# A change to a kernel

A Trainium2 kernel in raw Bass. Each change is traced through the code before it is run; then its result is given, and at the end why.

## The inputs

The reference program's inputs, by name, type and shape:

~~~text
x: float32 [128, 64, 256]
adj: int32 [128, 64, 64]
L0_gnn_W_proj: float32 [256, 256]
L0_gnn_W_att: float32 [8, 64]
L0_gnn_b_att: float32 [8]
L1_gnn_attn_w: float32 [3, 512]
L1_gnn_attn_b: float32 [3]
L1_gnn_W1: float32 [3, 256, 1024]
L1_gnn_b1: float32 [3, 1024]
L1_gnn_W2: float32 [3, 1024, 256]
L1_gnn_b2: float32 [3, 256]
L1_gnn_g1: float32 [3, 256]
L1_gnn_beta1: float32 [3, 256]
L1_gnn_g2: float32 [3, 256]
L1_gnn_beta2: float32 [3, 256]
~~~

## The kernel

This version passes the check below. Parts that the changes do not touch are left out, as marked.

~~~python
from contextlib import ExitStack
import concourse.bass as bass
from concourse import mybir
F32 = mybir.dt.float32
F32R = mybir.dt.float32r
I32 = mybir.dt.int32
ALU = mybir.AluOpType
ACT = mybir.ActivationFunctionType
AX = mybir.AxisListType.X
P = 128
NEG = -1e30
SLOPE = 0.2
EPS = 1e-5
def at_least(eng, sem, value):
    if not isinstance(value, int) or value > 0:
        eng.wait_ge(sem, value)
def pause(eng, sem, value, own):
    if not isinstance(value, int) or value > 0:
        eng.wait_ge(sem, value)
        eng.sem_inc(own, 1)
class Steps:
    def __init__(self, eng, sem, per):
        self.eng, self.sem, self.per, self.base, self.k = eng, sem, per, 0, 0
    def unit(self, n):
        assert self.k in (0, self.per), self.k
        self.base, self.k = n * self.per, 0
    def resume(self, n, k):
        assert self.k in (k, self.per), self.k
        self.base, self.k = n * self.per, k
    def done(self, instruction):
        self.k += 1
        instruction.then_inc(self.sem, 1)
    def wait(self):
        self.eng.wait_ge(self.sem, self.base + self.k)
def graph_net(nc, x, adj, w_proj, w_att, b_att, attn_w, attn_b, w1, b1, w2, b2, g1, beta1, g2, beta2, out):
    B, N, D = x.shape
    H, K2 = w_att.shape
    HK = K2 // 2
    L, _, F = w1.shape
    NT = B * N // P
    GPT = P // N
    KD = D // P
    CF = F // P
    TG = 4
    NG = NT // TG
    TOK = TG * P
    QG = 4
    LAPS = NG // QG
    SLOTS = L * QG
    WC = D + 2 * H
    HC = HK + 1
    HP = H // 2
    RING = 2
# ... lines 54 to 56 left out
    res_d = nc.dram_tensor("first_block_out", (P, NT, D), F32, kind="Internal").ap()
    act_d = nc.dram_tensor("second_block_in", (P, NT, D), F32, kind="Internal").ap()
    def row(ap, n):
        return ap.rearrange("(a n) -> a n", a=1).broadcast_to([P, n])
    ctx = ExitStack()
    with ctx:
        def sb(name, shape, dt=F32, where=None):
            return (where or ctx).enter_context(nc.sbuf_tensor(name, shape, dt))
        def sem(name):
            return ctx.enter_context(nc.semaphore(name))
        bank = [ctx.enter_context(nc.psum_tensor(f"bank{i}", [P, 512], F32)) for i in range(6)]
        heads2 = ctx.enter_context(nc.psum_tensor("bank6_7", [P, 2, 512], F32))
        bank += [heads2[:, 0, :], heads2[:, 1, :]]
        ident = sb("ident", [P, P])
        node_of = sb("node_of", [P, N])
        same_graph = sb("same_graph", [P, P])
        minus_half = sb("minus_half", [P, TG])
        w1_hi, w1_lo = (sb(n, [P, L, KD, F], F32R) for n in ("w1_hi", "w1_lo"))
        w2_hi, w2_lo = (sb(n, [P, L, CF, D], F32R) for n in ("w2_hi", "w2_lo"))
        b1_col = sb("b1_col", [P, L, CF])
        g1_row = sb("g1_row", [P, L, D])
        att_row = sb("att_row", [P, L, 2, D])
        attb_row = sb("attb_row", [P, L])
        first = ExitStack()
        with first:
            wcat = sb("wcat", [P, KD, WC], where=first)
            batt_row = sb("batt_row", [P, H], where=first)
            b1_raw = sb("b1_raw", [P, L, CF], where=first)
            g1_col, beta1_col = (sb(n, [P, L, KD], where=first) for n in ("g1_col", "beta1_col"))
            raw = sb("raw_weights", [P, L, KD * F], where=first)
            s_w1 = [sem(f"w1_loaded{l}") for l in range(L)]
            s_w2, s_ready = sem("w2_loaded"), sem("w2_seen")
            s_col, s_rows, s_cat, s_batt = sem("columns_loaded"), sem("rows_loaded"), sem("wcat_loaded"), sem("batt_loaded")
            s_fill, s_const, s_same = sem("consts_filled"), sem("consts_made"), sem("same_graph_made")
            s_su = sem("wcat_steps")
            s_bias, s_b1 = sem("bias_products"), sem("bias_kept")
            s_whi, s_wlo, s_w2lo = sem("weight_hi"), sem("w1_lo_made"), sem("w2_lo_made")
            W1P, W2P = KD * F // 4, L * CF * D // (NT - 16)
            XR = 16
            xin = sb("xin", [P, XR, D], where=first)
            adjin = sb("adjin", [P, XR, N], I32, where=first)
            hrelu = sb("hrelu", [P, 2, D], where=first)
            hT = sb("hT", [P, 2, D], where=first)
            xh = sb("xh", [P, 4, H, HC], where=first)
            xh_other = sb("xh_other", [P, 4, HP, HC], where=first)
            src_hi, src_lo = (sb(n, [P, 4, H], F32R, where=first) for n in ("src_hi", "src_lo"))
            a_dst = sb("a_dst", [P, 4, H], where=first)
            dst_diag = sb("dst_diag", [P, 2, H, N], where=first)
            no_edge = sb("no_edge", [P, 2, N], F32R, where=first)
            ident_r = sb("ident_r", [P, P], F32R, where=first)
# ... lines 107 to 122 left out
            q_st = sem("first_stored")
            q_zero = sem("first_filled")
            q_mv, q_rs, q_nmr, q_h = sem("q_mean_var"), sem("q_rstd"), sem("q_shift"), sem("q_h")
            q_tr, q_hT = sem("q_h_turned"), sem("q_hT_kept")
            q_xp, q_xh, q_asd, q_diag = sem("q_proj"), sem("q_xh"), sem("q_src_dst"), sem("q_diag")
            q_bc, q_d, q_e = sem("q_masked_spread"), sem("q_shifted"), sem("q_weights")
            q_cp, q_identr, q_xs, q_own_pe = sem("q_scores_kept"), sem("q_ident_r"), sem("q_xh_other"), sem("q_tensor_paused")
            q_wt, q_ev, q_ag = sem("q_weights_T"), sem("q_weights_T_kept"), sem("q_heads")
            q_res, q_mean, q_act = sem("q_res"), sem("q_mean"), sem("q_act")
            blk = first.enter_context(nc.Block())
            HEAD, LAG = 16, 10
            FIRST_PART = 2
            assert W2P * (NT - HEAD) == L * CF * D
            def steps(eng, step):
                for tau in range(HEAD):
                    step(tau, tau)
                with eng.Fori(HEAD // 4, NT // 4) as i:
                    for t in range(4):
                        step(i * 4 + t, t)
                for tau in range(NT, NT + LAG):
                    step(tau, tau)
            def has(T):
                return not isinstance(T, int) or 0 <= T < NT
            def splits_w1(tau):
                return isinstance(tau, int) and FIRST_PART <= tau < FIRST_PART + 4 * L
            def splits_w2(tau):
                return not isinstance(tau, int)
            def raw_part(tau):
                return raw[:].rearrange("p l f -> p (l f)").rearrange("p (n d) -> p n d", d=W2P)[:, tau - HEAD, :]
            def w2_part(w, tau):
                return w.rearrange("p l c d -> p (l c d)").rearrange("p (n d) -> p n d", d=W2P)[:, tau - HEAD, :]
            def counted(S):
                return not isinstance(S, int) or 0 <= S < NT + 9
            @blk.sync
            def _(sp):
                def load_group(g, part):
                    pause(sp, q_ld, 32 * g, q_own_sp)
                    sp.dma_start(xin[:, part * 4:part * 4 + 4, :], x_v[:, bass.ts(g, 4), :]).then_inc(q_ld, 16)
                    sp.dma_start(adjin[:, part * 4:part * 4 + 4, :], adj_v[:, bass.ts(g, 4), :]).then_inc(q_ld, 16)
                def store_group(g, half):
                    pause(sp, q_res, 4 * g + 4, q_own_sp)
                    pause(sp, q_act, 4 * g + 4, q_own_sp)
                    pause(sp, q_st, 32 * g, q_own_sp)
                    sp.dma_start(res_d[:, bass.ts(g, 4), :], x_res[:, half * 4:half * 4 + 4, :]).then_inc(q_st, 16)
                    sp.dma_start(act_d[:, bass.ts(g, 4), :], x_act[:, half * 4:half * 4 + 4, :]).then_inc(q_st, 16)
                with nc.allow_non_contiguous_dma(reason="small columns, broadcast rows"):
                    for k in range(KD):
                        sp.dma_start(wcat[:, k, 0:D], w_proj[k * P:(k + 1) * P, :]).then_inc(s_cat, 16)
                    for i in range(2):
                        sp.dma_start(watt_row[:, i], w_att[:, i * HK:(i + 1) * HK].rearrange("(a h) k -> a h k", a=1)
                                     .broadcast_to([P, H, HK])).then_inc(s_cat, 16)
                    sp.dma_start(beta1_col[:], beta1.rearrange("l (c p) -> p l c", p=P)).then_inc(s_col, 16)
                    sp.dma_start(b1_raw[:], b1.rearrange("l (c p) -> p l c", p=P)).then_inc(s_col, 16)
                    sp.dma_start(g1_col[:], g1.rearrange("l (c p) -> p l c", p=P)).then_inc(s_col, 16)
                    load_group(0, 0)
                    sp.dma_start(batt_row[:], row(b_att, H)).then_inc(s_batt, 16)
                    for g in range(1, 4):
                        load_group(g, g)
                    sp.dma_start(g1_row[:].rearrange("p l d -> p (l d)"),
                                 row(g1.rearrange("l d -> (l d)"), L * D)).then_inc(s_rows, 16)
                    sp.dma_start(att_row[:].rearrange("p l a d -> p (l a d)"),
                                 row(attn_w.rearrange("l d -> (l d)"), L * 2 * D)).then_inc(s_rows, 16)
                    sp.dma_start(attb_row[:], row(attn_b, L)).then_inc(s_rows, 16)
                def exchange(T, r):
                    pause(sp, q_xh, T + 1, q_own_sp)
                    pause(sp, q_ag, T - 3, q_own_sp)
                    pause(sp, q_xs, 32 * T, q_own_sp)
                    sp.dma_start(xh_other[0:N, r % 4], xh[N:P, r % 4, 0:HP]).then_inc(q_xs, 16)
                    sp.dma_start(xh_other[N:P, r % 4], xh[0:N, r % 4, HP:H]).then_inc(q_xs, 16)
                def step(tau, t, m):
                    if has(tau - 4):
                        exchange(tau - 4, t - 4)
                    if t % 4 == 3 and (not isinstance(tau, int) or 4 <= m + 2 < NG):
                        pause(sp, q_res, (m - 1) * 4, q_own_sp)
                        load_group(m + 2, (t // 4 + 2) % 4)
                    if t % 4 == 1 and (not isinstance(tau, int) or 0 <= m - 3 < NG):
                        store_group(m - 3, (t // 4 - 3) % 2)
                for tau in range(16):
                    step(tau, tau, tau // 4)
                with sp.Fori(1, NT // 16 - 1) as i:
                    for t in range(16):
                        step(i * 16 + t, t, i * 4 + t // 4)
                for tau in range(NT - 16, NT + LAG):
                    step(tau, tau, tau // 4)
                for g in range((NT + LAG - 2) // 4 - 2, NG):
                    store_group(g, g % 2)
                sp.wait_ge(q_st, 32 * NG)
            @blk.tensor
            def _(pe):
                def step(tau, t):
                    if isinstance(tau, int) and tau < 2 * L:
# ... lines 214 to 217 left out
                        for c in range(half * CF // 2, (half + 1) * CF // 2):
                            for k in range(KD):
                                mm = pe.matmul(bank[7][:, H * HC + l * CF + c:H * HC + l * CF + c + 1],
                                               raw[:, l, k * F + c * P:k * F + (c + 1) * P], beta1_col[:, l, k:k + 1],
                                               start=(k == 0), stop=(k == KD - 1))
                        mm.then_inc(s_bias, 1)
                    T, r = tau - 2, (t - 2)
                    if has(T):
# ... lines 226 to 229 left out
                        for k in range(KD):
                            mm = pe.transpose(bank[r % 2][:, k * P:(k + 1) * P], hrelu[:, r % 2, k * P:(k + 1) * P], ident[:])
                        mm.then_inc(q_tr, 1)
                    T, r = tau - 8, (t - 8)
                    if has(T):
# ... lines 235 to 239 left out
                        for p in range(HP):
                            for e in range(2):
                                for g in range(GPT):
                                    rows = slice(e * N, (e + 1) * N)
                                    value = xh[rows, r % 4, e * HP + p, :] if e == g else xh_other[rows, r % 4, p, :]
                                    mm = pe.matmul(heads2[g * N:(g + 1) * N, e, p * P:p * P + HC],
                                                   weights_T[rows, r % 2, p, g * N:(g + 1) * N], value, start=True, stop=True)
                        mm.then_inc(q_ag, 1)
                    T, r = tau - 7, (t - 7)
                    if has(T):
                        pe.wait_ge(q_e, T + 1)
                        at_least(pe, q_ev, T)
                        for p in range(HP):
                            mm = pe.transpose(bank[5][:, p * P:(p + 1) * P], weights[:, p].rearrange("p e j -> p (e j)"), ident[:])
                        mm.then_inc(q_wt, 1)
                    T, r = tau - 3, (t - 3)
                    if has(T):
                        if isinstance(T, int) and T == 0:
                            pe.wait_ge(s_su, 2 * KD * 2)
                        pe.wait_ge(q_hT, T + 1)
                        at_least(pe, q_xh, T - 1)
                        at_least(pe, q_asd, 3 * (T - 1))
                        for k in range(KD):
                            mm = pe.matmul(bank[2 + r % 2][:, 0:WC], hT[:, r % 2, k * P:(k + 1) * P], wcat[:, k, :],
                                           start=(k == 0), stop=(k == KD - 1))
                        mm.then_inc(q_xp, 1)
                    T, r = tau - 5, (t - 5)
                    if has(T):
# ... lines 268 to 272 left out
                        S = bank[4][:].rearrange("p (h j) -> p h j", h=H)
# ... lines 274 to 278 left out
                        pe.matmul(bank[4][:], same_graph[:], dst_diag[:, r % 2].rearrange("p h j -> p (h j)"),
                                  start=False, stop=True).then_inc(q_bc, 1)
                steps(pe, step)
            @blk.scalar
            def _(act):
                act.wait_ge(s_cat, 16 * (KD + 2))
                for l in range(L):
                    act.dma_start(raw[:, l].rearrange("p (c f) -> p c f", c=KD),
                                  w1[l].rearrange("(c p) f -> p c f", p=P)).then_inc(s_w1[l], 16)
                def step(tau, t):
                    w1_part = tau - FIRST_PART
                    if splits_w1(tau):
                        l, q = w1_part // 4, w1_part % 4
                        if w1_part == 0:
                            act.wait_ge(s_col, 48)
                        act.wait_ge(s_bias, 2 * (l + 1))
                        act.activation(w1_hi[:, l].rearrange("p c f -> p (c f)")[:, q * W1P:(q + 1) * W1P],
                                       raw[:, l, q * W1P:(q + 1) * W1P], ACT.Copy,
                                       scale=g1_col[:, l, q // 2:q // 2 + 1]).then_inc(s_whi, 1)
                    if splits_w2(tau):
                        act.copy(w2_part(w2_hi, tau), raw_part(tau)).then_inc(s_whi, 1)
                    T, r = tau - 2, (t - 2)
                    if has(T):
                        act.wait_ge(q_tr, T + 1)
                        at_least(act, q_xp, T - 1)
                        act.copy(hT[:, r % 2, :], bank[r % 2][:, 0:D]).then_inc(q_hT, 1)
                    T, r = tau - 1, (t - 1)
                    if has(T):
                        act.wait_ge(q_nmr, T + 1)
                        at_least(act, q_tr, T - 1)
                        act.activation(hrelu[:, r % 2, :], xin[:, T % XR, :], ACT.Relu,
                                       bias=nmr[:, r % 4, 0:1], scale=rstd[:, r % 4, 0:1]).then_inc(q_h, 1)
                    T, r = tau - 4, (t - 4)
                    if has(T):
                        act.wait_ge(q_xp, T + 1)
                        at_least(act, q_ag, T - 3)
                        at_least(act, q_xs, 32 * (T - 3))
                        if isinstance(T, int) and T == 0:
                            act.wait_ge(q_zero, 1)
                        act.copy(xh[:, r % 4, :, 0:HK], bank[2 + r % 2][:, 0:D].rearrange("p (h k) -> p h k", h=H)).then_inc(q_xh, 1)
                    T, r = tau - 7, (t - 7)
                    if has(T):
                        act.wait_ge(q_wt, T + 1)
                        at_least(act, q_ag, T - 1)
                        act.copy(weights_T[:, r % 2].rearrange("p h i -> p (h i)"), bank[5][:]).then_inc(q_ev, 1)
                    T, r = tau - 10, (t - 10)
                    if has(T):
                        act.wait_ge(q_nmr, T + 10)
                        if r % 4 == 0:
                            at_least(act, q_st, 8 * (T - 4))
                        act.activation(x_act[:, T % 8, :],
                                       x_res[:, T % 8, :], ACT.Relu,
                                       bias=nmr[:, (r + 1) % 4, 1:2], scale=rstd[:, (r + 1) % 4, 1:2]).then_inc(q_act, 1)
                    T = tau - 5
                    if has(T):
                        act.wait_ge(q_bc, T + 1)
                        at_least(act, q_vs, 2 * T - 1)
                        act.copy(scored[:].rearrange("p h j -> p (h j)"), bank[4][:]).then_inc(q_cp, 1)
                    T, r = tau - 6, (t - 6)
                    if has(T):
                        act.wait_ge(q_d, T + 1)
                        at_least(act, q_wt, T)
                        act.activation(weights[:].rearrange("p h e j -> p e h j"),
                                       shifted[:].rearrange("p (e h) j -> p e h j", e=2), ACT.Exp).then_inc(q_e, 1)
                    if isinstance(tau, int) and tau == HEAD - 1:
                        act.wait_ge(s_w2, 16 * L)
                        act.sem_inc(s_ready, 1)
                steps(act, step)
            @blk.gpsimd
            def _(pool):
                pool.memset(ident[:], 0.0).then_inc(s_fill, 1)
                pool.memset(node_of[:], 0.0).then_inc(s_fill, 1)
                pool.memset(minus_half[:], -0.5).then_inc(s_const, 1)
                pool.wait_ge(s_fill, 2)
                pool.affine_select(out=ident[:], in_=ident[:], compare_op=ALU.not_equal, fill=1.0, base=0,
                                   pattern=[[-1, P]], channel_multiplier=1).then_inc(s_const, 1)
                pool.affine_select(out=node_of[:], in_=node_of[:], compare_op=ALU.not_equal, fill=1.0, base=0,
                                   pattern=[[-1, N]], channel_multiplier=1).then_inc(s_fill, 1)
                pool.wait_ge(s_fill, 3)
                pool.affine_select(out=node_of[:], in_=node_of[:], compare_op=ALU.not_equal, fill=1.0, base=-N,
                                   pattern=[[-1, N]], channel_multiplier=1).then_inc(s_const, 1)
                pool.wait_ge(s_const, 3)
                def step(tau, t):
                    S, r = tau - 1, (t - 1)
                    if counted(S):
                        pool.wait_ge(q_mv, S + 1)
                        at_least(pool, q_act, S - 12)
                        pool.tensor_tensor(rstd[:, r % 4, :], vare[:, r % 4, :], minus_half[:, 0:2], ALU.pow).then_inc(q_rs, 1)
                        pool.wait_ge(q_rs, S + 1)
                        pool.tensor_tensor(nmr[:, r % 4, :], neg[:, r % 4, :], rstd[:, r % 4, :], ALU.mult).then_inc(q_nmr, 1)
                    if splits_w2(tau):
                        pool.wait_ge(s_whi, 4 * L + 1 + (tau - HEAD))
                        pool.tensor_tensor(w2_part(w2_lo, tau), raw_part(tau),
                                           w2_part(w2_hi, tau).bitcast(F32), ALU.subtract).then_inc(s_w2lo, 1)
                    if splits_w1(tau) and (tau - FIRST_PART) % 4 == 3:
                        l = (tau - FIRST_PART) // 4
                        pool.wait_ge(s_wlo, 4 * (l + 1))
                        pool.dma_start(raw[:, l].rearrange("p (c d) -> p c d", c=CF),
                                       w2[l].rearrange("(c p) d -> p c d", p=P)).then_inc(s_w2, 16)
                    T, r = tau - 8, (t - 8)
                    if has(T):
                        pool.wait_ge(q_vh, 2 * T + 2)
                        if r % 4 == 0:
                            at_least(pool, q_st, 8 * (T - 4))
                        pool.tensor_tensor(x_res[:, T % 8, :], headout[:], xin[:, T % XR, :], ALU.add).then_inc(q_res, 1)
                    T, r = tau - 4, (t - 4)
                    if has(T):
                        pool.wait_ge(q_asd, 3 * T + 1)
                        at_least(pool, q_bc, T - 1)
                        for hs in (slice(0, H // 2), slice(H // 2, H)):
                            pool.tensor_tensor(dst_diag[:, r % 2, hs], node_of[:].unsqueeze(1).broadcast_to([P, H // 2, N]),
                                               a_dst[:, r % 4, hs].unsqueeze(2).broadcast_to([P, H // 2, N]),
                                               ALU.mult).then_inc(q_diag, 1)
                steps(pool, step)
                pool.wait_ge(s_w2lo, NT - HEAD)
                pool.wait_ge(s_rows, 16 * 3)
            @blk.vector
            def _(dve):
                dve.memset(same_graph[:], 0.0).then_inc(s_same, 1)
                dve.wait_ge(s_same, 1)
                for g in range(GPT):
                    dve.memset(same_graph[g * N:(g + 1) * N, g * N:(g + 1) * N], 1.0).then_inc(s_same, 1)
                dve.wait_ge(s_cat, 16 * (KD + 2))
                done = 0
                for k in range(KD):
                    for i in range(2):
                        if done:
# ... lines 406 to 418 left out
                def step(tau, t):
# ... lines 420 to 436 left out
                    T = tau - 8
                    if has(T):
                        heads.unit(T)
                        dve.wait_ge(q_ag, T + 1)
                        G = heads2[:].rearrange("p e (h k) -> p (e h) k", k=P)
# ... lines 442 to 445 left out
                    if has(scores):
                        score.wait()
                        at_least(dve, q_e, scores)
                        dve.tensor_tensor(shifted[:], leaky[:], top[:].unsqueeze(2).broadcast_to([P, H, N]),
                                          ALU.subtract).then_inc(q_d, 1)
                    if has(T):
                        heads.wait()
# ... lines 453 to 466 left out
                    if counted(tau):
                        last.then_inc(q_mean, 1)
                        dve.wait_ge(q_mean, tau + 1)
                        dve.tensor_scalar(neg[:, t % 4].unsqueeze(2), mv[:, t % 4, :, 0:1], -1.0, None, ALU.mult)
                        dve.tensor_scalar(vare[:, t % 4].unsqueeze(2), mv[:, t % 4, :, 1:2], EPS, None, ALU.add).then_inc(q_mv, 1)
                    T, r = tau - 4, (t - 4)
                    if has(T):
# ... lines 474 to 477 left out
                        X = bank[2 + r % 2]
# ... lines 479 to 482 left out
                        dve.tensor_tensor(src_lo[:, r % 4, :], X[:, D:D + H], src_hi[:, r % 4, :].bitcast(F32),
                                          ALU.subtract).then_inc(q_asd, 1)
                    if splits_w1(tau):
                        part = tau - FIRST_PART
                        l, q = part // 4, part % 4
                        high, low = (w[:, l].rearrange("p c f -> p (c f)")[:, q * W1P:(q + 1) * W1P] for w in (w1_hi, w1_lo))
                        dve.wait_ge(s_whi, part + 1)
                        dve.scalar_tensor_tensor(low, raw[:, l, q * W1P:(q + 1) * W1P], g1_col[:, l, q // 2:q // 2 + 1],
                                                 high.bitcast(F32), ALU.mult, ALU.subtract).then_inc(s_wlo, 1)
                steps(dve, step)
        second = ExitStack()
        with second:
# ... lines 495 to 509 left out
            TP = TG // 2
# ... lines 511 to 516 left out
            HRING = 3
            hid_hi, hid_lo = (sb(n, [P, HRING, TOK], F32R, where=second) for n in ("hid_hi", "hid_lo"))
# ... lines 519 to 523 left out
            HID, FF = (bank[0], bank[1], bank[4]), (bank[2], bank[3])
            SPREAD = ATT_T = bank[5]
            AGG = NT_B = (bank[6], bank[7])
            LAG = 2
# ... lines 528 to 545 left out
            def slots(eng, before, some, after):
                before()
                some(0, range(2), False)
                with eng.Fori(0, LAPS - 1) as i:
                    some(i, range(2, SLOTS + 2), False)
                some(LAPS - 1, range(2, SLOTS), True)
                after((LAPS - 1) * SLOTS + SLOTS - 1)
            def layer_group(s):
                return s % SLOTS // QG, s % QG
            def ahead(s, last):
                return [not last or s + n < SLOTS for n in (1, 2, 3)]
            @blk.sync
            def _(sp):
                def load(lap, g):
                    n = lap * QG + g
                    sp.dma_start(x_cur[:, g], act_d[:, bass.ts(n, TG), :]).then_inc(s_in[g], 16)
                    sp.dma_start(adj_raw[:, g], adj_v[:, bass.ts(n, TG), :]).then_inc(s_in[g], 16)
                def load_res(lap, g):
                    n = lap * QG + g
                    sp.dma_start(x_fin[:, g % 2], res_d[:, bass.ts(n, TG), :]).then_inc(s_res[g % 2], 16)
                def before():
                    load(0, 0)
                    with nc.allow_non_contiguous_dma(reason="broadcast rows"):
                        for dst, src, done in ((c1_row[:], beta1, s_b), (b2_row, b2, s_b),
                                               (g2_row[:], g2, s_g2), (beta2_row[:], beta2, s_g2)):
                            sp.dma_start(dst.rearrange("p l d -> p (l d)"),
                                         row(src.rearrange("l d -> (l d)"), L * D)).then_inc(done, 16)
                    for g in range(1, QG):
                        load(0, g)
                    for g in range(2):
                        load_res(0, g)
                def refill(i, g):
                    pause(sp, s_u, TG * (i * SLOTS + (L - 1) * QG + g + 1), s_own_sp)
                    load(i + 1, g)
                def put_out(i, g, more):
                    n = i * QG + g
                    pause(sp, s_fin, 2 * n + 6, s_own_sp)
                    sp.dma_start(out_v[:, bass.ts(n, TG), :], x_fin[:, g % 2]).then_inc(s_out[g % 2], 16)
                    pause(sp, s_out[g % 2], 16 * (i * (QG // 2) + g // 2 + 1), s_own_sp)
                    if g < 2:
                        load_res(i, g + 2)
                    elif more:
                        load_res(i + 1, g - 2)
                def exchange(i, s):
                    l, g = layer_group(s)
                    V = i * SLOTS + s
                    pause(sp, s_agg, V - 1, s_own_sp)
                    if l == 0:
                        pause(sp, s_in[g], 32 * (i + s // SLOTS + 1), s_own_sp)
                    else:
                        pause(sp, s_x, 4 * (V - QG) + 12, s_own_sp)
                    pause(sp, s_xo, 32 * V, s_own_sp)
                    sp.dma_start(x_other[0:N, s % 2], x_cur[N:P, g, 0:TP]).then_inc(s_xo, 16)
                    sp.dma_start(x_other[N:P, s % 2], x_cur[0:N, g, TP:TG]).then_inc(s_xo, 16)
                def some(i, which, last):
                    for s in which:
                        nxt, nxt2, nxt3 = ahead(s, last)
                        g = s - (L - 1) * QG
                        if nxt2:
                            exchange(i, s + 2)
                        if 0 <= g - 2:
                            put_out(i, g - 2, not last)
                        if 0 <= g + 1 < QG and not last:
                            refill(i, g + 1)
                def after(U):
                    for g in range(QG - 2, QG):
                        put_out(LAPS - 1, g, False)
                def all_before():
                    before()
                    exchange(0, 0)
                    exchange(0, 1)
                slots(sp, all_before, some, after)
            @blk.tensor
            def _(pe):
                def spread(V, s):
                    pe.wait_ge(s_dg, 2 * V + 2)
                    at_least(pe, s_atk, V)
                    pe.matmul(SPREAD[:, 0:TG * N], same_graph_r[:], diag_hi[:].rearrange("p t j -> p (t j)"),
                              start=True, stop=False)
                    pe.matmul(SPREAD[:, 0:TG * N], same_graph_r[:], diag_lo[:].rearrange("p t j -> p (t j)"),
                              start=False, stop=True).then_inc(s_spread, 1)
                def turn_attn(V, s):
                    pe.wait_ge(s_at, V + 1)
                    for t in range(TP):
                        mm = pe.transpose(ATT_T[:, t * P:(t + 1) * P], attn[:, t].rearrange("p e j -> p (e j)"), ident[:])
                    mm.then_inc(s_atT, 1)
                def aggregate(V, s):
                    l, q = layer_group(s)
                    pause(pe, s_atk, V + 1, s_own_pe)
                    pause(pe, s_xo, 32 * V + 32, s_own_pe)
                    for t in range(TP):
                        for e in range(2):
                            for g in range(GPT):
                                rows = slice(e * N, (e + 1) * N)
                                value = x_cur[rows, q, e * TP + t, :] if e == g else x_other[rows, s % 2, t, :]
                                mm = pe.matmul(AGG[e][g * N:(g + 1) * N, t * D:(t + 1) * D],
                                               attn_T[rows, t, g * N:(g + 1) * N], value, start=True, stop=True)
                    mm.then_inc(s_agg, 1)
                def turn_n(V, s):
                    for k in range(KD):
                        if k == 0:
                            pe.wait_ge(s_n, TG * (V + 1))
                        for t in range(TG):
                            mm = pe.transpose(NT_B[k][:, t * P:(t + 1) * P], n_tok[:, s % 2, t, k * P:(k + 1) * P], ident[:])
                        mm.then_inc(s_nT, 1)
                def hidden(U, s, c):
                    l, g = layer_group(s)
                    if c == 0:
                        pe.wait_ge(s_nlo, KD * (U + 1))
                    at_least(pe, s_split, CF * U + c - 2)
                    for k in range(KD):
                        for p, (w, a) in enumerate(((w1_hi, nT_hi), (w1_hi, nT_lo), (w1_lo, nT_hi))):
                            mm = pe.matmul(HID[(CF * s + c) % 3][:], w[:, l, k, c * P:(c + 1) * P], a[:, s % 2, k, :],
                                           start=(k == 0 and p == 0), stop=(k == KD - 1 and p == 2))
                    mm.then_inc(s_hid, 1)
                def output(U, s, c):
                    l, g = layer_group(s)
                    r = (CF * s + c) % HRING
                    pe.wait_ge(s_split, CF * U + c + 1)
                    if c == 0:
                        at_least(pe, s_y, TG * U)
                    for t in range(TG):
                        for p, (a, w) in enumerate(((hid_hi, w2_hi), (hid_hi, w2_lo), (hid_lo, w2_hi))):
                            mm = pe.matmul(FF[t // 2][:, (t % 2) * D:(t % 2 + 1) * D], a[:, r, t * P:(t + 1) * P],
                                           w[:, l, c, :], start=(c == 0 and t % 2 == 0 and p == 0),
                                           stop=(c == CF - 1 and p == 2), skip_group_check=True)
                    mm.then_inc(s_ff, 1)
                def before():
                    pe.wait_ge(s_samer, 1)
                    spread(0, 0)
                    turn_attn(0, 0)
                    aggregate(0, 0)
                    spread(1, 1)
                    turn_n(0, 0)
                def some(i, which, last):
                    for s in which:
                        U = i * SLOTS + s
                        nxt, nxt2, nxt3 = ahead(s, last)
                        for c in range(CF):
                            hidden(U, s, c)
                            if c >= LAG:
                                output(U, s, c - LAG)
                            if nxt and c == 0:
                                turn_attn(U + 1, s + 1)
                            if nxt and c == 1:
                                aggregate(U + 1, s + 1)
                            if nxt2 and c == 2:
                                spread(U + 2, s + 2)
                            if nxt and c == 5:
                                turn_n(U + 1, s + 1)
                        for c in range(CF - LAG, CF):
                            output(U, s, c)
                slots(pe, before, some, lambda U: None)
            @blk.scalar
            def _(act):
                def gelu(U, s, c):
                    l, g = layer_group(s)
                    h = HID[(CF * s + c) % 3]
                    act.wait_ge(s_hid, CF * U + c + 1)
                    act.activation(h[:], h[:], ACT.Gelu, bias=b1_col[:, l, c:c + 1]).then_inc(s_gelu, 1)
                def high(U, s, c):
                    act.wait_ge(s_gelu, CF * U + c + 1)
                    at_least(act, s_ff, CF * U + c + 1 - HRING)
                    act.copy(hid_hi[:, (CF * s + c) % HRING, :], HID[(CF * s + c) % 3][:]).then_inc(s_hi, 1)
                def norm_y(U, par, ts):
                    for t in ts:
                        act.wait_ge(s_nmf, U + 1)
                        act.activation(y_tok[:, par, t, :], y_tok[:, par, t, :], ACT.Identity, bias=nm_f[:, t:t + 1],
                                       scale=rs_f[:, t:t + 1]).then_inc(s_yn, 1)
                def exp(V, s):
                    act.wait_ge(s_sh, V + 1)
                    at_least(act, s_atT, V)
                    act.activation(attn[:].rearrange("p t e j -> p e t j"),
                                   shifted2[:].rearrange("p (e t) j -> p e t j", e=2), ACT.Exp).then_inc(s_at, 1)
                def keep_attn(V, s):
                    act.wait_ge(s_atT, V + 1)
                    at_least(act, s_agg, V)
                    act.copy(attn_T[:].rearrange("p t i -> p (t i)"), ATT_T[:, 0:TP * P]).then_inc(s_atk, 1)
                def norm_n(V, s):
                    act.wait_ge(s_nma, V + 1)
                    for t in range(TG):
                        act.activation(n_tok[:, s % 2, t, :], n_tok[:, s % 2, t, :], ACT.Identity, bias=nm_a[:, t:t + 1],
                                       scale=rs_a[:, t:t + 1]).then_inc(s_n, 1)
                def split_n(V, s):
                    for k in range(KD):
                        act.wait_ge(s_nT, KD * V + k + 1)
                        act.copy(nT_hi[:, s % 2, k, :], NT_B[k][:]).then_inc(s_nhi, 1)
                def before():
                    exp(0, 0)
                    keep_attn(0, 0)
                    norm_n(0, 0)
                    split_n(0, 0)
                    exp(1, 1)
                def some(i, which, last):
                    for s in which:
                        U = i * SLOTS + s
                        nxt, nxt2, nxt3 = ahead(s, last)
                        for c in range(CF):
                            gelu(U, s, c)
                            if nxt and c == 0:
                                keep_attn(U + 1, s + 1)
                            high(U, s, c)
                            if s > 0 and c in (2, 3):
                                norm_y(U - 1, (s - 1) % 2, range(2 * c - 4, 2 * c - 2))
                            if nxt and c == 4:
                                norm_n(U + 1, s + 1)
                            if nxt and c == 5:
                                split_n(U + 1, s + 1)
                        if nxt2:
                            exp(U + 2, s + 2)
                def after(U):
                    norm_y(U, (SLOTS - 1) % 2, range(TG))
                slots(act, before, some, after)
            @blk.gpsimd
            def _(pool):
                pool.sem_inc(s_fin, 4)
                pool.sem_inc(s_x, 8)
                HALF = (slice(0, TG // 2), slice(TG // 2, TG))
                def post(i, s):
                    l, g = layer_group(s)
                    U = i * SLOTS + s
# ... lines 767 to 776 left out
                def finish(i, s):
                    l, g = layer_group(s)
                    U = i * SLOTS + s
                    if s % SLOTS // QG == L - 1:
                        pool.wait_ge(s_res[g % 2], 16 * (i * (QG // 2) + g // 2 + 1))
                        for n, h in enumerate(HALF):
                            pool.wait_ge(s_x, 4 * U + 11 + n)
                            pool.tensor_tensor(x_fin[:, g % 2, h], x_fin[:, g % 2, h], y_tok[:, s % 2, h],
                                               ALU.add).then_inc(s_fin, 1)
                def make_base(V, s):
                    l, g = layer_group(s)
                    pool.wait_ge(s_n, TG * (V + 1))
                    pool.wait_ge(s_nT, KD * (V + 1))
                    base = n_tok[:, s % 2]
                    for h in HALF:
                        pool.tensor_tensor(base[:, h], base[:, h], g1_row[:, l].unsqueeze(1).broadcast_to([P, TG // 2, D]),
                                           ALU.mult).then_inc(s_base, 1)
                    for n, h in enumerate(HALF):
                        pool.wait_ge(s_base, 4 * V + 1 + n)
                        pool.tensor_tensor(base[:, h], base[:, h], c1_row[:, l].unsqueeze(1).broadcast_to([P, TG // 2, D]),
                                           ALU.add).then_inc(s_base, 1)
                def scale_n(V):
                    pool.wait_ge(s_vea, V + 1)
                    at_least(pool, s_n, TG * V)
                    pool.tensor_tensor(rs_a[:], ve_a[:], minus_half[:], ALU.pow).then_inc(s_rsa, 1)
                    pool.wait_ge(s_rsa, V + 1)
                    pool.tensor_tensor(nm_a[:], ng_a[:], rs_a[:], ALU.mult).then_inc(s_nma, 1)
                def scale_y(U):
                    pool.wait_ge(s_vef, U + 1)
                    at_least(pool, s_yn, TG * U)
                    pool.tensor_tensor(rs_f[:], ve_f[:], minus_half[:], ALU.pow).then_inc(s_rsf, 1)
                    pool.wait_ge(s_rsf, U + 1)
                    pool.tensor_tensor(nm_f[:], ng_f[:], rs_f[:], ALU.mult).then_inc(s_nmf, 1)
                def before():
                    pool.wait_ge(s_b, 32)
                    pool.tensor_tensor(c1_row[:], c1_row[:], b2_row, ALU.add).then_inc(s_c1, 1)
                    scale_n(0)
                    pool.wait_ge(s_c1, 1)
                    pool.wait_ge(s_g2, 32)
                def some(i, which, last):
                    for s in which:
                        U = i * SLOTS + s
                        nxt, nxt2, nxt3 = ahead(s, last)
                        make_base(U, s)
                        if s > 0:
                            scale_y(U - 1)
                        if s > 1:
                            finish(i, s - 2)
                        if nxt:
                            scale_n(U + 1)
                        if s > 0:
                            post(i, s - 1)
                def after(U):
                    finish(LAPS - 1, SLOTS - 2)
                    scale_y(U)
                    post(LAPS - 1, SLOTS - 1)
                    finish(LAPS - 1, SLOTS - 1)
                slots(pool, before, some, after)
            @blk.vector
            def _(dve):
                dve.tensor_copy(same_graph_r[:], same_graph[:]).then_inc(s_samer, 1)
                score = Steps(dve, s_sc, 9)
                def low(U, s, c):
                    r = (CF * s + c) % HRING
                    dve.wait_ge(s_hi, CF * U + c + 1)
                    dve.tensor_tensor(hid_lo[:, r, :], HID[(CF * s + c) % 3][:], hid_hi[:, r, :].bitcast(F32),
                                      ALU.subtract).then_inc(s_split, 1)
                def take_y(i, s):
                    U = i * SLOTS + s
                    dve.wait_ge(s_ff, CF * (U + 1))
                    dve.wait_ge(s_base, 4 * U + 4)
                    dve.wait_ge(s_x, 4 * U + 4)
                    if 0 <= s - 2 - (L - 1) * QG:
                        dve.wait_ge(s_fin, 2 * (i * QG + s + 1 - (L - 1) * QG))
                    elif s < 2:
                        dve.wait_ge(s_fin, 2 * (i * QG + s + 1))
                    for t in range(TG):
                        dve.tensor_tensor(y_tok[:, s % 2, t, :], FF[t // 2][:, (t % 2) * D:(t % 2 + 1) * D], n_tok[:, s % 2, t, :],
                                          ALU.add).then_inc(s_y, 1)
                def stats_y(U, s):
                    for t in range(TG):
                        dve.wait_ge(s_y, TG * U + t + 1)
                        dve.bn_stats(st_f[:, t, :], y_tok[:, s % 2, t, :]).then_inc(s_stf, 1)
                def spread_y(U):
                    at_least(dve, s_nmf, U)
                    pause(dve, s_stf, TG * U + TG, s_own)
                    for t in range(TG):
                        dve.bn_aggr(mv_f[:, t, :], st_f[:, t, :]).then_inc(s_mvf, 1)
                    dve.wait_ge(s_mvf, TG * U + TG)
                    dve.tensor_scalar(ng_f[:].unsqueeze(2), mv_f[:, :, 0:1], -1.0, None, ALU.mult)
                    dve.tensor_scalar(ve_f[:].unsqueeze(2), mv_f[:, :, 1:2], EPS, None, ALU.add).then_inc(s_vef, 1)
                def dots_of(i, s, ts):
                    l, g = layer_group(s)
                    V = i * SLOTS + s
# ... lines 871 to 881 left out
                def diagonal(i, s):
                    l, g = layer_group(s)
                    V = i * SLOTS + s
# ... lines 885 to 889 left out
                    dve.wait_ge(s_dhi, 2 * V + 1)
                    dve.tensor_tensor(dst_lo[:], s_dst[:], dst_hi[:].bitcast(F32), ALU.subtract).then_inc(s_dhi, 1)
                    dve.tensor_tensor(diag_hi[:], node_of[:].unsqueeze(1).broadcast_to([P, TG, N]),
                                      dst_hi[:].bitcast(F32).unsqueeze(2).broadcast_to([P, TG, N]), ALU.mult).then_inc(s_dg, 1)
                    dve.wait_ge(s_dhi, 2 * V + 2)
                    dve.tensor_tensor(diag_lo[:], node_of[:].unsqueeze(1).broadcast_to([P, TG, N]),
                                      dst_lo[:].unsqueeze(2).broadcast_to([P, TG, N]), ALU.mult).then_inc(s_dg, 1)
                    if l == 0:
                        score.done(dve.tensor_tensor(mask_sum[:], adj_raw[:, g], node_of[:].unsqueeze(1).broadcast_to([P, TG, N]),
# ... lines 899 to 905 left out
                def scores(i, s):
                    l, g = layer_group(s)
                    V = i * SLOTS + s
# ... lines 909 to 920 left out
                    dve.tensor_tensor(shifted2[:], leaky2[:], top2[:].unsqueeze(2).broadcast_to([P, TG, N]),
                                      ALU.subtract).then_inc(s_sh, 1)
                def row_sums(V):
                    dve.wait_ge(s_at, V + 1)
                    dve.tensor_reduce(row_sum[:].rearrange("p (e t) -> p e t", e=2), attn[:].rearrange("p t e j -> p e t j"),
                                      AX, ALU.add).then_inc(s_inv, 1)
                def row_invs(V):
                    dve.wait_ge(s_inv, 2 * V + 1)
                    dve.reciprocal(row_inv[:], row_sum[:]).then_inc(s_inv, 1)
                def residual(i, s):
                    l, g = layer_group(s)
                    V = i * SLOTS + s
                    dve.wait_ge(s_agg, V + 1)
                    dve.wait_ge(s_inv, 2 * V + 2)
                    for t in range(TG):
                        dve.scalar_tensor_tensor(n_tok[:, s % 2, t, :], AGG[t // 2][:, (t % 2) * D:(t % 2 + 1) * D],
                                                 row_inv[:, t:t + 1], x_cur[:, g, t, :], ALU.mult, ALU.add).then_inc(s_u, 1)
                def stats_n(V, s):
                    for t in range(TG):
                        dve.wait_ge(s_u, TG * V + t + 1)
                        dve.bn_stats(st_a[:, t, :], n_tok[:, s % 2, t, :]).then_inc(s_sta, 1)
                def spread_n(V):
                    at_least(dve, s_nma, V)
                    pause(dve, s_sta, TG * V + TG, s_own)
                    for t in range(TG):
                        dve.bn_aggr(mv_a[:, t, :], st_a[:, t, :]).then_inc(s_mva, 1)
                    dve.wait_ge(s_mva, TG * V + TG)
                    dve.tensor_scalar(ng_a[:].unsqueeze(2), mv_a[:, :, 0:1], -1.0, None, ALU.mult)
                    dve.tensor_scalar(ve_a[:].unsqueeze(2), mv_a[:, :, 1:2], EPS, None, ALU.add).then_inc(s_vea, 1)
                def split_n(V, s):
                    for k in range(KD):
                        dve.wait_ge(s_nhi, KD * V + k + 1)
                        dve.tensor_tensor(nT_lo[:, s % 2, k, :], NT_B[k][:], nT_hi[:, s % 2, k, :].bitcast(F32),
                                          ALU.subtract).then_inc(s_nlo, 1)
                def before():
                    dots_of(0, 0, range(TG))
                    diagonal(0, 0)
                    scores(0, 0)
                    dots_of(0, 1, range(TG))
                    diagonal(0, 1)
                    row_sums(0)
                    row_invs(0)
                    residual(0, 0)
                    stats_n(0, 0)
                    spread_n(0)
                    scores(0, 1)
                    split_n(0, 0)
                    dots_of(0, 2, range(TG))
                    diagonal(0, 2)
                def some(i, which, last):
                    for s in which:
                        U = i * SLOTS + s
                        nxt, nxt2, nxt3 = ahead(s, last)
                        if s > 0:
                            take_y(i, s - 1)
                        if nxt:
                            row_sums(U + 1)
                        if s > 0:
                            stats_y(U - 1, s - 1)
                        if nxt:
                            row_invs(U + 1)
                        if s > 0:
                            spread_y(U - 1)
                        low(U, s, 0)
                        low(U, s, 1)
                        if nxt:
                            residual(i, s + 1)
                            stats_n(U + 1, s + 1)
                        low(U, s, 2)
                        if nxt:
                            spread_n(U + 1)
                        low(U, s, 3)
                        if nxt2:
                            scores(i, s + 2)
                        low(U, s, 4)
                        low(U, s, 5)
                        if nxt:
                            split_n(U + 1, s + 1)
                        low(U, s, 6)
                        if nxt3:
                            dots_of(i, s + 3, range(0, 2))
                        low(U, s, 7)
                        if nxt3:
                            dots_of(i, s + 3, range(2, 4))
                            diagonal(i, s + 3)
                def after(U):
                    take_y(LAPS - 1, SLOTS - 1)
                    stats_y(U, SLOTS - 1)
                    spread_y(U)
                slots(dve, before, some, after)
_INS = ['x', 'adj', 'L0_gnn_W_proj', 'L0_gnn_W_att', 'L0_gnn_b_att', 'L1_gnn_attn_w', 'L1_gnn_attn_b', 'L1_gnn_W1',
        'L1_gnn_b1', 'L1_gnn_W2', 'L1_gnn_b2', 'L1_gnn_g1', 'L1_gnn_beta1', 'L1_gnn_g2', 'L1_gnn_beta2']
_OUTS = [((128, 64, 256), 'float32')]
def kernel(**inputs):
# ... lines 1015 to 1020 left out
    for name in _INS:
        a = _np.ascontiguousarray(inputs[name])
        arrays[f"in_{name}_dram"] = a
        args.append(nc.dram_tensor(f"in_{name}_dram", a.shape, _mybir.dt.from_np(a.dtype), kind="ExternalInput").ap())
    for i, (shape, dtype) in enumerate(_OUTS):
        dt = _mybir.dt.from_np(_np.dtype(dtype))
        args.append(nc.dram_tensor(f"out_{i}_dram", shape, dt, kind="ExternalOutput").ap())
# ... lines 1028 to 1032 left out
~~~

## The check

Each version is built for the chip and then run in the instruction-level simulator with its race detector on. The run must end, and the outputs must be finite and agree with the reference within bounds. A version can fail by a data race, a semaphore race, a deadlock, NaN or inf, wrong values, a read of memory that it has not written, or a refusal by the build. The simulator fills memory that was never written with NaN and refuses most reads of bytes that still belong to an earlier tile.

## Change 1, to the kernel above

~~~diff
--- before.py
+++ after.py
@@ -72,7 +72,7 @@
         same_graph = sb("same_graph", [P, P])
         minus_half = sb("minus_half", [P, TG])
         w1_hi, w1_lo = (sb(n, [P, L, KD, F], F32R) for n in ("w1_hi", "w1_lo"))
-        w2_hi, w2_lo = (sb(n, [P, L, CF, D], F32R) for n in ("w2_hi", "w2_lo"))
+        w2_both = sb("w2_both", [P, L, CF, 2, 2, D // 2], F32R)
         b1_col = sb("b1_col", [P, L, CF])
         g1_row = sb("g1_row", [P, L, D])
         att_row = sb("att_row", [P, L, 2, D])
@@ -149,8 +149,8 @@
                 return not isinstance(tau, int)
             def raw_part(tau):
                 return raw[:].rearrange("p l f -> p (l f)").rearrange("p (n d) -> p n d", d=W2P)[:, tau - HEAD, :]
-            def w2_part(w, tau):
-                return w.rearrange("p l c d -> p (l c d)").rearrange("p (n d) -> p n d", d=W2P)[:, tau - HEAD, :]
+            def w2_part(half, tau):
+                return w2_both[:].rearrange("p l c n h d -> p (l c n) h d")[:, tau - HEAD, half, :]
             def counted(S):
                 return not isinstance(S, int) or 0 <= S < NT + 9
             @blk.sync
@@ -296,7 +296,7 @@
                                        raw[:, l, q * W1P:(q + 1) * W1P], ACT.Copy,
                                        scale=g1_col[:, l, q // 2:q // 2 + 1]).then_inc(s_whi, 1)
                     if splits_w2(tau):
-                        act.copy(w2_part(w2_hi, tau), raw_part(tau)).then_inc(s_whi, 1)
+                        act.copy(w2_part(0, tau), raw_part(tau)).then_inc(s_whi, 1)
                     T, r = tau - 2, (t - 2)
                     if has(T):
                         act.wait_ge(q_tr, T + 1)
@@ -368,8 +368,8 @@
                         pool.tensor_tensor(nmr[:, r % 4, :], neg[:, r % 4, :], rstd[:, r % 4, :], ALU.mult).then_inc(q_nmr, 1)
                     if splits_w2(tau):
                         pool.wait_ge(s_whi, 4 * L + 1 + (tau - HEAD))
-                        pool.tensor_tensor(w2_part(w2_lo, tau), raw_part(tau),
-                                           w2_part(w2_hi, tau).bitcast(F32), ALU.subtract).then_inc(s_w2lo, 1)
+                        pool.tensor_tensor(w2_part(1, tau), raw_part(tau),
+                                           w2_part(0, tau).bitcast(F32), ALU.subtract).then_inc(s_w2lo, 1)
                     if splits_w1(tau) and (tau - FIRST_PART) % 4 == 3:
                         l = (tau - FIRST_PART) // 4
                         pool.wait_ge(s_wlo, 4 * (l + 1))
@@ -665,10 +665,12 @@
                     if c == 0:
                         at_least(pe, s_y, TG * U)
                     for t in range(TG):
-                        for p, (a, w) in enumerate(((hid_hi, w2_hi), (hid_hi, w2_lo), (hid_lo, w2_hi))):
-                            mm = pe.matmul(FF[t // 2][:, (t % 2) * D:(t % 2 + 1) * D], a[:, r, t * P:(t + 1) * P],
-                                           w[:, l, c, :], start=(c == 0 and t % 2 == 0 and p == 0),
-                                           stop=(c == CF - 1 and p == 2), skip_group_check=True)
+                        both = w2_both[:, l, c].rearrange("p n h d -> p h n d")
+                        part = FF[t // 2][:, (t % 2) * D:(t % 2 + 1) * D]
+                        pe.matmul(part.unsqueeze(1).broadcast_to([P, 2, D]), hid_hi[:, r, t * P:(t + 1) * P], both,
+                                  start=(c == 0 and t % 2 == 0), stop=False, skip_group_check=True)
+                        mm = pe.matmul(part, hid_lo[:, r, t * P:(t + 1) * P], both[:, 0],
+                                       start=False, stop=(c == CF - 1), skip_group_check=True)
                     mm.then_inc(s_ff, 1)
                 def before():
                     pe.wait_ge(s_samer, 1)
~~~

### Trace

1. The diff, hunk by hunk.
- Allocation: `w2_hi` and `w2_lo` are replaced by `w2_both`, `[P, L, CF, 2, 2, D // 2]`, F32R, in the outer context.
- `w2_part(half, tau)` now indexes `w2_both` as `p (l c n) h d`.
- Scalar queue: the `act.copy` writes half 0 and still increments `s_whi`.
- Pool queue: the subtract writes half 1, reads half 0 and `raw`, and still increments `s_w2lo`.
- `output`: the three matmuls per t become two. The first streams a 4-D view `both` into `part.unsqueeze(1).broadcast_to([P, 2, D])` in bank 2 or 3. The second adds the `hid_lo` product. `s_ff` is still incremented by the last one.

2. Sizes. The output shape gives B=128, N=64, D=256, so NT=64, GPT=2 and KD=2. `low(U, s, 7)` and `CF - LAG` fit CF=8. The assertion `W2P * (NT - HEAD) == L * CF * D` gives W2P * 48 = L * 2048. The new layout needs W2P = D // 2 = 128, hence L = 3. `splits_w1` ending at 2 + 4L = 14, before HEAD = 16, agrees with that. The lines that bind the input shapes are partly left out. With L=3, the old pair took 2 * 3 * 8 * 256 * 4 = 49152 bytes per partition, and the new tensor takes 3 * 8 * 2 * 2 * 128 * 4 = 49152. Space does not grow.

3. Does the preparation put each weight in the right place? At tau=16 the index is 0: l=0, c=0, n=0, and `raw_part` gives flat columns 0:128 of `raw`, which is w2 row block c=0, d 0:128. At tau=17 it is n=1, raw columns 128:256, so d 128:256. At tau=40 the index is 24: 24 = (1*8+4)*2+0, and raw columns 3072:3200 are l=1, offset 1024, c=4, d 0:128. At tau=63 the index is 47, l=2, c=7, n=1, the last chunk. The dimensions l, c, n have strides 8192, 1024*... checked more exactly in the next step.

4. Correction of the strides: one (l, c) holds 2*2*128 = 512 elements, so c has stride 512, l has 4096, and n has 256. Since 4096 = 8*512 and 512 = 2*256, `(l c n)` is one uniform step of 256. h has step 128. A loop-held tau therefore gives a linear offset. Every one of the 48 chunks is written in both halves.

5. Ordering of the preparation. Are the raw bytes present? At tau=15, `act.wait_ge(s_w2, 16 * L)` precedes the first copy. Pool waits `s_whi >= 4 * L + 1 + (tau - HEAD)`: 13 at tau=16, 60 at tau=63. The scalar queue supplies 12 from w1 and one per copy, so 13 through 60. The pool wait covers the half 0 it reads and, behind it, the w2 load. The end of the first block has `pool.wait_ge(s_w2lo, NT - HEAD)`, that is 48. Neither queue's writes overlap, because half 0 and half 1 are separate 128-element runs. The second block reads `w2_both` only after this block. This part is sound.

6. Operand legality of the first matmul. `w2_both[:, l, c]` is [128, 2, 2, 128], turned to p h n d: free steps 128, 256, 1 and counts 2, 2, 128. That is 512 moving columns, the maximum. Three free dimensions fit the 4-D operand layout. Order of streaming: h=0 with d 0..255, then h=1 with d 0..255. Thus moving columns 0..255 are w2_hi in full and 256..511 are w2_lo in full. The output is [128, 2, 256] with steps 0 and 1: it stays in one bank and has 512 elements against 512. The shapes differ in rank (2x256 against 2x2x128); no printed line shows whether the builder compares more than the count. Both inputs are F32R, and partitions come from dim 0.

7. What does a repeated output element do? Columns 0..255 of `part` are named twice. The intent is that the second visit adds hid_hi x w2_lo to the hid_hi x w2_hi laid down by the first visit. The Trainium skill's PSUM page describes two modes. Without `first_mm`, each element is overwritten where its bit is clear and added where it is set. With `first_mm`, the region's bits are cleared and the elements described by the destination pattern have their bits set "while overwriting". The skill does not state the result of a matmul that names an output element twice.

8. Trip c=0, t=0. FF[0] is bank 2, columns 0:256, `start=True`. The bank's bits are cleared. Visit one writes hi x w2_hi. Visit two is under the same `first_mm` instruction, whose stated rule is to overwrite, so it replaces the sum by hi x w2_lo. Then the second matmul, `start=False`, adds hid_lo x w2_hi. What remains for c=0 is two small correction terms. The principal product of chunk 0 is missing. The passing code avoided this because `start` held only for p == 0, with p == 1 a separate instruction.

9. Trip c=0, t=1. Columns 256:512 of bank 2, `start=False`. The bits there were cleared by t=0. If elements are taken one after another, visit one overwrites and sets, and visit two adds: right. If the old contents and bits are taken once for the whole instruction, the second visit wins and hi x w2_hi is lost here also. t=2 behaves like t=0 in bank 3, t=3 like t=1.

10. Middle trip c=4, t=0: `start=False`, bits set. Sequential adding gives both products. A gathered update with repeated targets keeps old + hi x w2_lo only. Last trip c=7, t=3: `stop` moves to the second matmul, and s_ff reaches CF*(U+1). The second matmul's `both[:, 0]` is [P, n=2, d=128], steps 256 and 1, which is w2_hi in d order, 256 columns into 256. It is right.

11. Size of the loss. On the rule of step 8, token tiles t=0 and t=2 lack one of the eight hidden chunks' main contribution in each layer. That is a share of the feed-forward sum of ordinary magnitude, not a rounding matter, and `take_y` feeds it through normalisation into `x_fin`. The values stay finite.

12. Waits around `output`. `s_split >= CF*U+c+1` still precedes the reads of `hid_hi` and `hid_lo`, `s_y >= TG*U` still precedes the c=0 overwrite, and `s_ff` sits on the last matmul, which by TensorE's program-order completion covers the earlier ones. No wait was removed. Banks 2 and 3 are read by `take_y` only after s_ff. No race or deadlock arises.

13. Weighing. Layout, space and semaphores hold. The deciding access is the zero-step output under `start=True`. By the stated `first_mm` rule it loses the hi x hi product of chunk 0, and a gathered update would lose more. Two alternatives remain: an implementation that clears once and then accumulates element by element would give right sums, and a builder check on the output view could refuse it. The forecast is finite but wrong values.

Verdict before the run: it gives wrong values (chance of passing: 27 in 100).

### Result

The version was refused by the build.

~~~text
AssertionError: Matmult output 0 (bank2): the access pattern [[512, 128], [0, 2], [1, 256]] ([step, count] pairs, steps in elements) names some elements more than once. No semaphore wait can go between two writes of one instruction, and bass does not define which of them stays (an accumulating DMA loses additions). Name each element once, or split the instruction into several, each waiting for the one before to complete.
  line 700, in _: slots(pe, before, some, lambda U: None)
  line 548, in slots: some(0, range(2), False)
  line 689, in some: output(U, s, c - LAG)
  line 670, in output: pe.matmul(part.unsqueeze(1).broadcast_to([P, 2, D]), hid_hi[:, r, t * P:(t + 1) * P], both,
~~~

## Why change 1 failed

Another version passed the same check. Against the failing version (the hunks that bear on the fault; 7 others are left out):

~~~diff
--- before.py
+++ after.py
@@ -665,12 +665,10 @@
                     if c == 0:
                         at_least(pe, s_y, TG * U)
                     for t in range(TG):
-                        both = w2_both[:, l, c].rearrange("p n h d -> p h n d")
-                        part = FF[t // 2][:, (t % 2) * D:(t % 2 + 1) * D]
-                        pe.matmul(part.unsqueeze(1).broadcast_to([P, 2, D]), hid_hi[:, r, t * P:(t + 1) * P], both,
-                                  start=(c == 0 and t % 2 == 0), stop=False, skip_group_check=True)
-                        mm = pe.matmul(part, hid_lo[:, r, t * P:(t + 1) * P], both[:, 0],
-                                       start=False, stop=(c == CF - 1), skip_group_check=True)
+                        for p, (a, w) in enumerate(((hid_hi, w2_hi), (hid_hi, w2_lo), (hid_lo, w2_hi))):
+                            mm = pe.matmul(FF[t // 2][:, (t % 2) * D:(t % 2 + 1) * D], a[:, r, t * P:(t + 1) * P],
+                                           w[:, l, c, :], start=(c == 0 and t % 2 == 0 and p == 0),
+                                           stop=(c == CF - 1 and p == 2), skip_group_check=True)
                     mm.then_inc(s_ff, 1)
                 def before():
                     pe.wait_ge(s_samer, 1)
~~~

The fault is the destination of the first matmul in `output`: `part.unsqueeze(1).broadcast_to([P, 2, D])`. `part` is 256 columns of a bank whose row holds 512 fp32 elements. The added dimension has step 0 and count 2, which gives exactly the message's `[[512, 128], [0, 2], [1, 256]]`. The output therefore names 128 × 256 distinct elements, each twice. The edit meant the first visit to add `hid_hi` times the high weights and the second to add `hid_hi` times the low weights, all inside one instruction.

The builder meets it while unrolling `some(0, range(2), False)`. `output` is first called at c = 2, as `output(U, s, c - LAG)` for chunk 0, and its t = 0 matmul targets `bank2`. The assertion is raised there, before any program exists.

The deciding rule comes from the message: an output must name each element once, since no semaphore wait can go between two writes of one instruction and which write stays is undefined.

The repair's `output` hunk cures this. It restores the loop over `(hid_hi, w2_hi), (hid_hi, w2_lo), (hid_lo, w2_hi)`, so each product is its own matmul onto `FF[t // 2][:, (t % 2) * D:(t % 2 + 1) * D]`, with no repeated element.

On a chip. The build refuses this version, so no program exists and nothing reaches a chip.

The trace in hindsight. Steps 6 and 7 located the right access, but step 8 turned an open question into a rule: "Visit two is under the same `first_mm` instruction, whose stated rule is to overwrite". Step 7 had just said that the result of a repeated element is not stated. The wrong-value estimate of step 11 rests on that assumption and is not run.

Step 6 asked only whether the builder compares ranks, and step 13 put a refusal last. The printed `broadcast_to([P, 2, D])` on an output already gave step 0, count 2: 512 named columns over 256 real ones. The skill's DMA page warns of such a destination for DMAs and gives the same reason, that no wait fits between two writes of one DMA. It does not cover matmuls, but it made the operand's legality the first question.

Step 12's "No race" covered waits between instructions only. Step 3's unfinished strides are corrected in step 4. The lost product named in step 8 cannot arise by this route in the passing version, where the products are separate matmuls.

To carry over. When a change merges accumulating matmuls by giving the output a step-0 or otherwise repeating dimension, count distinct output elements against named ones before working out any sums. If they differ, expect the builder to refuse it.
